# A change to a kernel

A Trainium2 kernel in raw Bass. Each change is traced through the code before it is run; then its result is given, and at the end why.

## The inputs

From the reference program:

~~~python
kernel_name = 'mk_hybrid_d1_jaxref_r8_8ed3bf'
~~~

The reference program's inputs, by name, type and shape:

~~~text
L0_attn_a_hidden_tokens: float32 [2, 2048, 128]
L0_attn_a_W_in: float32 [128, 644]
L0_attn_a_conv_w: float32 [384, 4]
L0_attn_a_conv_b: float32 [384]
L0_attn_a_dt_bias: float32 [4]
L0_attn_a_A_log: float32 [4]
L0_attn_a_D_param: float32 [4]
L0_attn_a_norm_w: float32 [256]
L0_attn_a_W_out: float32 [256, 128]
L0_attn_a_rms_w: float32 [128]
L0_attn_a_mlp_w1: float32 [128, 512]
L0_attn_a_mlp_b1: float32 [512]
L0_attn_a_mlp_w2: float32 [512, 128]
L0_attn_a_mlp_b2: float32 [128]
L0_attn_b_W1: float32 [64, 128]
L0_attn_b_b1: float32 [128]
L0_attn_b_W2: float32 [128, 128]
L0_attn_b_b2: float32 [128]
L0_ffn_weight: float32 [128, 128]
L0_ffn_bias: float32 [128]
~~~

## The kernel

This version passes the check below. Parts that the changes do not touch are left out, as marked.

~~~python
from contextlib import ExitStack
import numpy as np
import concourse.bass as bass
from concourse import mybir
F32 = mybir.dt.float32
I32 = mybir.dt.int32
ALU = mybir.AluOpType
ACT = mybir.ActivationFunctionType
AX_X = mybir.AxisListType.X
P = 128
B, T, D = 2, 2048, 128
C = T // P
S = T // P
# ... lines 14 to 26 left out
def run_steps(eng, count, body):
    body(0, 0)
    body(1, 1)
    with eng.Fori(1, count // 2 - 1) as pair:
# ... lines 31 to 38 left out
class Order:
    def __init__(self, eng, sem):
        self.eng, self.sem, self.value = eng, sem, 0
    def add(self, ins):
        ins.then_inc(self.sem, 1)
        self.value = self.value + 1
    def wait(self, but=0):
        self.eng.wait_ge(self.sem, self.value - but)
    def then(self, ins):
        self.add(ins)
        self.wait()
    def steps(self, count, body):
        start, per = self.value, [None]
        def one(i, u):
# ... lines 53 to 55 left out
            if isinstance(i, int):
                n = self.value - before
                if per[0] is None:
                    per[0] = n
                assert per[0] == n
        run_steps(self.eng, count, one)
        self.value = start + per[0] * count
def build(nc, x, w_in, conv_w, conv_b, dt_bias, a_log, d_param, norm_w, w_out, rms_w, mlp_w1, mlp_b1,
          mlp_w2, mlp_b2, f_w1, f_b1, f_w2, f_b2, q_w, q_b, masks, dft, idft, pos, out):
    ctx = ExitStack()
    with ctx:
# ... lines 67 to 71 left out
        reg_xt = sb("reg_xt", [P, 8192])
# ... lines 73 to 97 left out
        Z = view(reg_zt, 0, "p (k r c) -> p k r c", k=S, r=2, c=B * D)
        TZ = view(reg_xt, 0, "p (k r c) -> p k r c", k=S, r=2, c=B * D)
# ... lines 100 to 122 left out
        XD4 = view(reg_xt, 4096, "p (u n) -> p u n", u=2, n=512)
        QV = view(reg_xt, 5120, "p (u n) -> p u n", u=2, n=512)
        QM = view(reg_xt, 6144, "p (u n) -> p u n", u=2, n=512)
        XQ = view(reg_xt, 7168, "p (u n) -> p u n", u=2, n=512)
# ... lines 127 to 175 left out
        flags = sb("flags", [P, 2])
        qs = sb("qs", [P, 2, 2, 16])
        bank = [ctx.enter_context(nc.psum_tensor(f"bank{n}", [P, 512], F32)) for n in range(8)]
        dve_order, pool_order = sem("dve_order"), sem("pool_order")
# ... lines 180 to 184 left out
        fs_ready, to_turn, turned = sem("fs_ready"), sem("to_turn"), sem("turned")
# ... lines 186 to 214 left out
        v_ready = [sem(f"v{n}_ready") for n in range(2)]
        q_ready = [sem(f"q{n}_ready") for n in range(2)]
        qt_psum = [sem(f"q{n}t_psum") for n in range(2)]
# ... lines 218 to 221 left out
        n3_ready, s1_psum, z_ready, fft_dve, fft_pool, s1i_psum, x3_ready = (
            sem(n) for n in ("n3_ready", "s1_psum", "z_ready", "fft_dve", "fft_pool", "s1i_psum", "x3_ready"))
# ... lines 224 to 226 left out
        def _(sp):
            def row(dst, src):
                return sp.dma_start(dst, src.rearrange("(o n) -> o n", o=1).broadcast_to((P, src.shape[0])))
            for dst, src in ((POS, pos), (FW1[:, :], f_w1), (FB1[:, :], f_b1.rearrange("(p o) -> p o", o=1)),
                             (FW2[:, :], f_w2)):
                sp.dma_start(dst, src).then_inc(ld_filter, 16)
# ... lines 233 to 241 left out
            sp.dma_start(G, dft.rearrange("p (s r k) -> p s r k", s=S, r=2)).then_inc(ld_g0, 16)
            row(ALB[:, :], a_log).then_inc(ld_params, 16)
            row(DPB[:, :], d_param).then_inc(ld_params, 16)
            sp.dma_start(NW[:, :], norm_w.rearrange("(m p) -> p m", p=P), allow_slow_non_contiguous=True).then_inc(ld_params, 16)
            sp.dma_start(WO[:, :, :], w_out.rearrange("(m p) n -> p m n", p=P)).then_inc(ld_params, 16)
            sp.dma_start(RW[:, :], rms_w.rearrange("(p o) -> p o", o=1)).then_inc(ld_params, 16)
            sp.dma_start(W1[:, :], mlp_w1).then_inc(ld_params, 16)
            sp.dma_start(B1[:, :], mlp_b1.rearrange("(m p) -> p m", p=P), allow_slow_non_contiguous=True).then_inc(ld_params, 16)
            sp.dma_start(W2[:, :, :], mlp_w2.rearrange("(m p) n -> p m n", p=P)).then_inc(ld_params, 16)
            row(B2[:, :], mlp_b2).then_inc(ld_params, 16)
            sp.dma_start(QW[:, :], q_w).then_inc(ld_params, 16)
            row(QB[:, :], q_b).then_inc(ld_params, 16)
            sp.wait_ge(ln1_ready, 1)
            for b in range(B):
                sp.dma_start(ln_dram[b].rearrange("c p n -> p c n"), LNN[:, :, b, :]).then_inc(ln_stored, 16)
            sp.wait_ge(ln_stored, 16 * B)
            for b in range(B):
                sp.dma_start(LNP[:, :, b, :],
                             ln_dram[b].rearrange("c p n -> (c p) n").rearrange("(p s) n -> p s n", s=S))\
                    .then_inc(ld_ln, 16)
            sp.wait_ge(fs_ready, 1)
            for b in range(B):
                sp.dma_start(XP[:, :, b, :], x[b].rearrange("(p s) d -> p s d", s=S)).then_inc(ld_xp, 16)
            for i in range(C):
                sp.wait_ge(mo_ready, i + 1)
                for b in range(B):
                    sp.dma_start(MP[i * (P // S):(i + 1) * (P // S), :, b, :],
                                 MO[:, i % 2, b, :]).then_inc(mo_stored[i % 2], 16)
            for b in range(B):
                sp.dma_start(X2[:, :, b, :], x[b].rearrange("(p s) d -> p s d", s=S)).then_inc(ld_x2, 16)
            for u in range(2):
                sp.wait_ge(mo_stored[u], 16 * B * C // 2)
            sp.dma_start(G, dft.rearrange("p (s r k) -> p s r k", s=S, r=2)).then_inc(ld_g, 16)
            sp.dma_start(GI, idft.rearrange("p (s r k) -> p s r k", s=S, r=2)).then_inc(ld_gi, 16)
            out_v = out.rearrange("b (p i s) d -> i b p s d", i=S // 2, s=2)
            def store_out(i, u):
                sp.wait_ge(ffn_done[1], i + 1)
                for b in range(B):
                    sp.dma_start(out_v[i, b, :, :, :],
                                 YO[:, u, :].rearrange("p (s b d) -> p s b d", s=2, b=B)[:, :, b, :])\
                        .then_inc(stored[u], 16)
# ... lines 283 to 301 stand in the diff
        TURNED = [(k, s0) for k in range(1, 4) for s0 in range(1, 4)]
# ... lines 303 to 311 stand in the diff
            else:
                for n, (k, s0) in enumerate(TURNED):
                    order.add(eng.tensor_scalar(tmp[:, n, :, c0:c1], z[:, 4 * k + s0, :, c0:c1],
                                                twiddle(k, s0, sg)[1], None, ALU.mult))
                order.wait()
                if not fused:
                    for k, s0 in TURNED:
                        a = z[:, 4 * k + s0, :, c0:c1]
                        order.add(eng.tensor_scalar(a, a, twiddle(k, s0, sg)[0], None, ALU.mult))
                    order.wait()
            for n, (k, s0) in enumerate(TURNED):
                cs = twiddle(k, s0, sg)[0]
                if helped:
                    eng.wait_ge(turned, before + n + 1)
                for r, op in ((0, ALU.add), (1, ALU.subtract)):
                    a, t = z[:, 4 * k + s0, r, c0:c1], tmp[:, n, 1 - r, c0:c1]
                    if fused:
                        order.add(eng.scalar_tensor_tensor(out=a, in0=a, scalar=cs, in1=t, op0=ALU.mult, op1=op))
                    else:
# ... lines 331 to 337 stand in the diff
            for b in range(B):
                lo, hi = max(c0, b * D), min(c1, (b + 1) * D)
                if lo < hi:
                    parts.append((slice(lo, hi), slice(lo - b * D, hi - b * D)))
            for c, f in parts:
                order.add(eng.tensor_tensor(tmp[:, :, 0, c], a[:, :, 1, c], FS[:, :, 1, f], ALU.mult))
                order.add(eng.tensor_tensor(tmp[:, :, 1, c], a[:, :, 0, c], FS[:, :, 1, f], ALU.mult))
            order.wait()
            for c, f in parts:
                for r in range(2):
                    order.add(eng.tensor_tensor(a[:, :, r, c], a[:, :, r, c], FS[:, :, 0, f], ALU.mult))
            order.wait()
            for c, f in parts:
                order.add(eng.tensor_tensor(dst[:, :, 0, c], a[:, :, 0, c], tmp[:, :, 0, c], ALU.subtract))
                order.add(eng.tensor_tensor(dst[:, :, 1, c], a[:, :, 1, c], tmp[:, :, 1, c], ALU.add))
            order.wait()
        X_SPLIT = B * D - POOL_COLS
        TILES = S // 2
        def stage_of(i, lag):
            return i - lag if 0 <= i - lag < TILES else None
        def rows4(i):
            return reg_xp[:, :].rearrange("p (i k d) -> p i k d", k=4, d=D)[:, i, :, :]
        def inverse_bank(s):
            return bank[s if s < S // 2 else 4 + s % 4]
        def blocks_of(a):
            return a.rearrange("p (n k) -> p n k", k=BLK)
        def wide_blocks(a):
            return a.unsqueeze(2).broadcast_to((P, a.shape[1], BLK))
        @block.gpsimd
        def _(pool):
            order = Order(pool, pool_order)
            def own_instruction():
                pool.wait_ge(consts_ready, 2)
            pool.memset(ONES[:, :], 1.0).then_inc(consts_ready, 1)
            pool.memset(HS[:, :, :], 0.0).then_inc(consts_ready, 1)
            pool.memset(UT[:, 0, :, 0:3], 0.0).then_inc(hist0_ready, 1)
            pool.wait_ge(zf_ready, S // 2)
            dft16(order, ZF, TF, FS, 1, (0, D), False)
            pool.memset(flags[:, 0:1], 0.0).then_inc(fs_ready, 1)
            pool.wait_ge(ld_proj, 16 * N_PROJ)
# ... lines 378 to 423 left out
                    stage(i + 2, u)
            run_steps(pool, C, scan)
            gate(C - 1, 1)
            def h_tail_step(i, u):
                own_instruction()
                pool.wait_ge(h_scaled, i + 1)
                pool.tensor_tensor(MP[:, i + S // 2, :, 0:D], MP[:, i + S // 2, :, 0:D], XP[:, i + S // 2, :, :],
                                   ALU.add).then_inc(h_tail, 1)
            run_steps(pool, S // 2, h_tail_step)
            pool.wait_ge(ld_x2, 16 * B)
            def mlp_residual(j):
                rt = RT[:, j % 2].rearrange("p (s b) d -> p s b d", b=B)
                if 2 * j < S // 2:
                    pool.wait_ge(h_rows, 2 * j + 2)
                else:
                    pool.wait_ge(h_tail, 2 * j + 2 - S // 2)
                if j >= 2:
                    pool.wait_ge(x1_ready, j - 1)
                order.then(pool.tensor_tensor(rt, X2[:, 2 * j:2 * j + 2], MP[:, 2 * j:2 * j + 2, :, 0:D], ALU.add))
                pool.tensor_tensor(RT[:, j % 2], RT[:, j % 2], B2[:, :].unsqueeze(1).broadcast_to((P, 4, D)),
                                   ALU.add).then_inc(rt_ready, 1)
            def quantised(j, n):
                u = j % 2
                pool.wait_ge(v_ready[n], j + 1)
                if j >= 2:
                    pool.wait_ge(qt_psum[n], j - 1)
                order.then(pool.tensor_tensor(QV[:, u, :], QV[:, u, :], QM[:, u, :], ALU.subtract))
                pool.tensor_tensor(blocks_of(XQ[:, u, :]), blocks_of(QV[:, u, :]), wide_blocks(qs[:, u, 0, :]),
                                   ALU.mult).then_inc(q_ready[n], 1)
            def ffn_residual(j, n):
                if j >= 2:
                    pool.wait_ge(ffn_done[n], j - 1)
                pool.tensor_tensor(RQ[:, j % 2, :].rearrange("p (k d) -> p k d", d=D), rows4(j),
                                   QB[:, :].unsqueeze(1).broadcast_to((P, 4, D)), ALU.add).then_inc(res_ready[n], 1)
            for i in range(TILES + 1):
                m, x, q = (stage_of(i, lag) for lag in (0, 1, 2))
                if m is not None:
                    mlp_residual(m)
                if q is not None:
                    quantised(q, 0)
# ... lines 464 to 479 stand in the diff
        def _(dve):
            order = Order(dve, dve_order)
            var_all, ST_all = var, ST
            def rsqrt(v, y, t=st_t[0], beside=lambda k: None):
                order.then(dve.tensor_scalar(t[:, :].bitcast(I32), v[:, :].bitcast(I32), 1, None,
                                             ALU.logical_shift_right))
                order.then(dve.tensor_scalar(y[:, :].bitcast(I32), t[:, :].bitcast(I32), -1.0,
                                             float(0x5f3759df), ALU.mult, ALU.add))
                for _ in range(3):
                    order.add(dve.tensor_tensor(t[:, :], y[:, :], y[:, :], ALU.mult))
                    beside(_)
                    order.wait()
                    order.then(dve.scalar_tensor_tensor(out=t[:, :], in0=t[:, :], scalar=-0.5, in1=v[:, :],
                                                        op0=ALU.mult, op1=ALU.mult))
                    order.then(dve.scalar_tensor_tensor(out=y[:, :], in0=t[:, :], scalar=1.5, in1=y[:, :],
                                                        op0=ALU.add, op1=ALU.mult))
            def moments(m, squares=False, cols=slice(0, 32)):
                a, b, c = (t[:, cols] for t in st_t)
                m, var, ST = m[:, cols], var_all[:, cols], ST_all[:, cols, :]
                order.add(dve.tensor_tensor(a[:, :], ST[:, :, 1], ST[:, :, 4], ALU.add))
                order.add(dve.tensor_tensor(b[:, :], ST[:, :, 1], ST[:, :, 4], ALU.subtract))
                order.then(dve.tensor_tensor(c[:, :], ST[:, :, 2], ST[:, :, 5], ALU.add))
                order.add(dve.tensor_scalar(m[:, :], a[:, :], 0.5, None, ALU.mult))
                order.add(dve.tensor_scalar(c[:, :], c[:, :], 1.0 / D, EPS, ALU.mult, ALU.add))
                order.then(dve.scalar_tensor_tensor(out=b[:, :], in0=b[:, :], scalar=0.25, in1=b[:, :],
                                                    op0=ALU.mult, op1=ALU.mult))
                order.then(dve.tensor_tensor(var[:, :], b[:, :], c[:, :], ALU.add))
                if squares:
                    order.then(dve.tensor_tensor(b[:, :], m[:, :], m[:, :], ALU.mult))
                    order.then(dve.tensor_tensor(var[:, :], var[:, :], b[:, :], ALU.add))
            def quantise(src, v, m, sc, inv, beside=lambda k: None):
                def then(k, ins):
                    order.add(ins)
                    done = order.value
                    beside(k)
                    dve.wait_ge(dve_order, done)
                then(0, dve.tensor_reduce(sc, blocks_of(src), AX_X, ALU.max, apply_absolute_value=True))
                then(1, dve.tensor_scalar(sc, sc, 1.0 / 7.5, 1e-30, ALU.mult, ALU.max))
                then(2, dve.reciprocal(inv, sc))
                then(3, dve.tensor_tensor(blocks_of(v), blocks_of(src), wide_blocks(inv), ALU.mult))
                then(4, dve.tensor_scalar(m.bitcast(I32), v.bitcast(I32), 0x7f800000, None, ALU.bitwise_and))
                then(5, dve.tensor_scalar(m, m, 1.0, 1.5 * 2.0 ** 20, ALU.max, ALU.mult))
                return dve.tensor_tensor(v, v, m, ALU.add)
# ... lines 523 to 532 left out
            order.wait()
            dve.wait_ge(ld_proj, 16 * N_PROJ)
            for k in range(TAPS):
                ins = dve.tensor_tensor(WC[:, k, :], WI[:, 2 * DIN:2 * DIN + 2 * NS], CWB[:, :, k], ALU.mult)
# ... lines 537 to 550 left out
            def conv(i, u):
# ... lines 552 to 560 left out
                for k in range(1, TAPS):
                    for m in range(2):
                        order.wait(1)
                        ins = dve.scalar_tensor_tensor(out=XC[:, u, m], in0=raw(m, k), scalar=CW[:, m, k:k + 1],
# ... lines 565 to 588 left out
            order.then(quantise(QW[:, :], SQ[:, 0, 0:P], SQ[:, 0, P:], qs[:, 0, 0, 0:NB], qs[:, 0, 1, 0:NB]))
            order.then(dve.tensor_tensor(SQ[:, 0, 0:P], SQ[:, 0, 0:P], SQ[:, 0, P:], ALU.subtract))
            dve.tensor_tensor(blocks_of(QW[:, :]), blocks_of(SQ[:, 0, 0:P]), wide_blocks(qs[:, 0, 0, 0:NB]),
                              ALU.mult).then_inc(wq_ready, 1)
            dve.wait_ge(dt_log, 1)
            order.then(dve.scalar_tensor_tensor(out=DT[:, :, :, :], in0=DTR[:, :, :, :], scalar=0.0,
# ... lines 595 to 605 left out
            def operands(i, u):
# ... lines 607 to 616 left out
                for b in range(B):
                    dve.wait_ge(exp_ready, 2 * i + b + 1)
                    ins = dve.tensor_tensor(MT[:, u, b], ES[:, u, b], GM[:, b, :].unsqueeze(1).broadcast_to((P, NH, P)),
                                            ALU.mult)
                ins.then_inc(operands_ready, 1)
            def results(i, u):
# ... lines 623 to 632 left out
                for b in range(B):
                    ins = dve.tensor_tensor(YN[:, u, b], bank[7 - 2 * b][:, 0:256].rearrange("p (h d) -> p h d", d=HD),
# ... lines 635 to 652 left out
            order.then(dve.tensor_scalar(var[:, :], MP[:, :, :, D:D + 1].rearrange("p s b o -> p (s b o)"),
                                         1.0 / DIN, EPS, ALU.mult, ALU.add))
            rsqrt(var, rgate)
            dve.memset(flags[:, 1:2], 0.0).then_inc(rgate_ready, 1)
# ... lines 657 to 661 left out
            def h_step(i, u):
                for b in range(B):
                    ins = dve.scalar_tensor_tensor(out=MP[:, i, b, 0:D], in0=MP[:, i, b, 0:D],
                                                   scalar=col(rgate, i, b), in1=XP[:, i, b, :],
                                                   op0=ALU.mult, op1=ALU.add)
                ins.then_inc(h_rows, 1)
                if reused(i, 1):
                    dve.wait_ge(h_rows, i)
                    row_stats(MP, i - 1)
            run_steps(dve, S // 2, h_step)
            dve.wait_ge(h_rows, S // 2)
            order.then(row_stats(MP, S // 2 - 1))
            moments(mean, squares=True, cols=slice(0, S))
            def tail_stats(s):
                dve.wait_ge(h_tail, s - S // 2 + 1)
                order.add(row_stats(MP, s))
            rsqrt(var[:, 0:S], rstd[:, 0:S], st_t[0][:, 0:S], lambda k: tail_stats(S // 2 + k))
            def hn(j, k):
                if k == 0 and j >= 2:
                    dve.wait_ge(hnt_psum, j - 1)
                ins = dve.tensor_scalar(HN[:, j % 2, k, :], MP[:, 2 * j + k // B, k % B, 0:D],
                                        rstd[:, 4 * j + k:4 * j + k + 1], None, ALU.mult)
                if k == 3:
                    ins.then_inc(hn_ready, 1)
            def mlp_out(j):
                dve.wait_ge(down_ready, j + 1)
                dve.wait_ge(rt_ready, j + 1)
                dve.tensor_tensor(rows4(j), bank[3][:, :].rearrange("p (k d) -> p k d", d=D), RT[:, j % 2], ALU.add)\
                    .then_inc(x1_ready, 1)
            def ffn_out(j):
                dve.wait_ge(ffn_psum[0], j + 1)
                dve.wait_ge(res_ready[0], j + 1)
                dve.tensor_tensor(rows4(j), bank[5][:, :].rearrange("p (k d) -> p k d", d=D),
                                  RQ[:, j % 2, :].rearrange("p (k d) -> p k d", d=D), ALU.add)\
                    .then_inc(ffn_done[0], 1)
            def row_moments(j, done, at, rows):
                dve.wait_ge(done, j + 1)
                for k in rows:
                    ins = dve.bn_stats(ST[:, at + k, :], rows4(j)[:, k, :])
                order.add(ins)
            def quant(j, n, beside=lambda k: None):
                u = j % 2
# ... lines 704 to 711 stand in the diff
            for s in range(S // 2 + 3, S):
                tail_stats(s)
            order.wait()
            moments(mean, squares=True, cols=slice(S, 2 * S))
            rsqrt(var[:, S:], rstd[:, S:], st_t[0][:, S:])
            for i in range(TILES + 3):
                nxt, x, q, f = (stage_of(i, lag) for lag in (-2, 1, 2, 3))
                def beside(k):
                    if x is not None:
                        if k == 0:
                            mlp_out(x)
                        if k in (1, 2):
                            row_moments(x, x1_ready, 0, (2 * k - 2, 2 * k - 1))
                    if f is not None:
                        if k == 3:
                            ffn_out(f)
                        if k in (4, 5):
                            row_moments(f, ffn_done[0], 4, (2 * k - 8, 2 * k - 7))
                if q is not None and q < TILES - 1:
                    quant(q, 0, beside)
                else:
                    for k in range(6):
                        beside(k)
                def hn_beside(k):
                    if nxt is not None:
                        hn(nxt, k)
                if x is None and f is None:
                    for k in range(4):
                        hn_beside(k)
                    continue
                order.wait()
                cols = slice(0 if x is not None else 4, 8 if f is not None else 4)
                nm, rs = rows_nmr[:, i % 2, cols], rows_rstd[:, i % 2, cols]
                moments(mean, cols=cols)
                rsqrt(var[:, cols], rs, st_t[0][:, cols], hn_beside)
                hn_beside(3)
                dve.scalar_tensor_tensor(out=nm, in0=mean[:, cols], scalar=-1.0, in1=rs, op0=ALU.mult, op1=ALU.mult)\
                    .then_inc(rows_ln, 1)
                dve.wait_ge(rows_ln, max(i, 1))
                if f is not None:
                    if f >= 2:
                        dve.wait_ge(s1_psum, 2 * f - 2)
                    for k in range(4):
# ... lines 755 to 769 stand in the diff
                                  XP[:, s, :, :], ALU.add).then_inc(x3_ready, 1)
            def x3_moments(s):
                dve.wait_ge(x3_ready, s + 1)
                for b in range(B):
                    ins = dve.bn_stats(ST[:, 2 * s + b, :], XP[:, s, b, :])
                order.add(ins)
            def factors(cols):
                order.wait()
                moments(mean, cols=cols)
                rsqrt(var[:, cols], rstd[:, cols], st_t[0][:, cols])
                dve.scalar_tensor_tensor(out=nmr[:, cols], in0=mean[:, cols], scalar=-1.0, in1=rstd[:, cols],
                                         op0=ALU.mult, op1=ALU.mult).then_inc(lnq_ready, 1)
            def finish(j):
                u = j % 2
                dve.wait_ge(ffn_psum[1], j + 1)
                dve.wait_ge(res_ready[1], j + 1)
                if j >= 2:
                    dve.wait_ge(stored[u], 8 * B * (j - u))
                dve.tensor_tensor(YO[:, u, :], bank[2 + u][:, :], RQ[:, u, :], ALU.add)\
                    .then_inc(ffn_done[1], 1)
            for s in range(S // 2):
                x3(s)
                if s >= 1:
                    x3_moments(s - 1)
            x3_moments(S // 2 - 1)
            factors(slice(0, S))
            for i in range(TILES + 2):
                q, f = stage_of(i, 0), stage_of(i, 2)
                def beside(k):
                    s = S // 2 + 4 * q + k
                    if k < 4:
                        x3(s)
                    if 1 <= k < 5:
                        x3_moments(s - 1)
                if i == 2:
                    factors(slice(S, 2 * S))
                if q is not None and q < 2:
                    quant(q, 1, beside)
                elif q is not None:
                    quant(q, 1, lambda k: finish(f) if k == 3 else None)
                else:
                    finish(f)
        @block.scalar
        def _(act):
# ... lines 814 to 944 left out
            def xhat(j, n, factors):
                if j >= 2:
                    act.wait_ge(v_ready[n], j - 1)
                for k in range(4):
                    nm, rs = factors(k)
                    ins = act.activation(XD4[:, j % 2, k * D:(k + 1) * D], rows4(j)[:, k, :], ACT.Identity,
                                         bias=nm, scale=rs)
                ins.then_inc(xhat_ready[n], 1)
            def take_q(j, n, src):
                act.wait_ge(qt_psum[n], j + 1)
                if j >= 2:
                    act.wait_ge(ffn_psum[n], j - 1)
                act.activation(XDT[:, j % 2, :], src[:, :], ACT.Copy).then_inc(qt_ready[n], 1)
            def take_z(s):
                act.wait_ge(s1_psum, s + 1)
                act.activation(Z[:, s, :, :].rearrange("p r c -> p (r c)"), bank[6 + s % 2][:, :], ACT.Copy)\
                    .then_inc(z_ready, 1)
            act.wait_ge(rgate_ready, 1)
            def h_scale(i, u):
                for b in range(B):
                    ins = act.activation(MP[:, i + S // 2, b, 0:D], MP[:, i + S // 2, b, 0:D], ACT.Copy,
                                         scale=rgate[:, :].rearrange("p (s b) -> p s b", b=B)[:, i + S // 2, b:b + 1])
                ins.then_inc(h_scaled, 1)
            run_steps(act, S // 2, h_scale)
            take_hnt(0)
            for i in range(TILES + 4):
                m, nxt, x, t, z = (stage_of(i, lag) for lag in (0, -1, 1, 2, 4))
                for f in range(FM):
                    if m is not None:
                        mlp_silu(m, f)
                    if z is not None and f < 2:
                        take_z(2 * z + f)
                if nxt is not None:
                    take_hnt(nxt)
                if x is not None:
                    act.wait_ge(rows_ln, i)
                    xhat(x, 0, lambda k: (rows_nmr[:, i % 2, k:k + 1], rows_rstd[:, i % 2, k:k + 1]))
                if t is not None and t < TILES - 1:
                    take_q(t, 0, bank[4])
                if x == TILES - 1:
                    take_q(x, 0, bank[4])
            c = slice(X_SPLIT, B * D)
            for n_turn, sg in enumerate((1, -1)):
                act.wait_ge(to_turn, n_turn + 1)
                for n, (k, s0) in enumerate(TURNED):
                    cs, sn = twiddle(k, s0, sg)
                    a = Z[:, 4 * k + s0, :, c]
                    act.activation(TZ[:, n, :, c], a, ACT.Copy, scale=sn)
                    act.activation(a, a, ACT.Copy, scale=cs).then_inc(turned, 1)
            for i in range(TILES + 2):
                x, t = stage_of(i, 0), stage_of(i, 2)
                if x is not None:
                    act.wait_ge(lnq_ready, 1 if x < TILES // 2 else 2)
                    xhat(x, 1, lambda k: (nmr[:, 4 * x + k:4 * x + k + 1], rstd[:, 4 * x + k:4 * x + k + 1]))
                if t is not None:
                    take_q(t, 1, bank[t % 2])
        @block.tensor
        def _(pe):
            pe.wait_ge(ld_filter, 16 * N_FILTER)
            for q in range(4):
                pe.matmul(bank[q][:, :], FW1[:, :], POS[:, q * 512:(q + 1) * 512], start=True, stop=True)\
                    .then_inc(f1_ready, 1)
            for q in range(4):
                pe.wait_ge(gelu_ready, q + 1)
                for s in range(4 * q, 4 * q + 4):
                    mm = pe.matmul(bank[4 + q][:, (s % 4) * D:(s % 4 + 1) * D], FHT[:, s * P:(s + 1) * P],
                                   FW2[:, :], start=True, stop=True)
                mm.then_inc(f2_ready, 1)
            pe.wait_ge(ld_g0, 16)
            for q in range(S // 2):
                pe.wait_ge(filt_ready, q // 2 + 1)
                if q >= 4:
                    pe.wait_ge(zf_ready, q - 3)
                for s in (2 * q, 2 * q + 1):
                    for r in range(2):
                        o = (s % 2) * 256 + r * P
                        mm = pe.matmul(bank[q % 4][:, o:o + P], G[:, s, r, :], FILT[:, s, :], start=True, stop=True)
                mm.then_inc(f3_ready, 1)
            pe.wait_ge(ld_proj, 16 * N_PROJ)
            pe.wait_ge(weights_ready, 1)
            pe.wait_ge(zf_ready, S // 2)
            def turn(i, u):
                pe.wait_ge(un_ready, i + 1)
                if reused(i, 1):
                    pe.wait_ge(ut_ready, i)
                for b in range(B):
                    mm = pe.transpose(bank[7][:, b * P:(b + 1) * P], UN[:, u, b, :], IDENT)
                mm.then_inc(unt_ready, 1)
            def project(i, u):
                pe.wait_ge(ut_ready, i + 1)
                if reused(i, 1):
                    pe.wait_ge(z_silu, i)
# ... lines 1037 to 1156 left out
            pe.wait_ge(intra_read, C)
            pe.transpose(bank[7][:, 256:384], QW[:, :], IDENT).then_inc(wqt_ready, 1)
            pe.wait_ge(wdt_ready, 1)
            def hn_turn(j):
                pe.wait_ge(hn_ready, j + 1)
                if j >= 1:
                    pe.wait_ge(hnt_ready, j)
                for k in range(4):
                    mm = pe.transpose(bank[0][:, k * P:(k + 1) * P], HN[:, j % 2, k, :], IDENT)
                mm.then_inc(hnt_psum, 1)
            def up(j):
                pe.wait_ge(hnt_ready, j + 1)
                for f in range(FM):
                    if FM * j + f >= 2:
                        pe.wait_ge(h1_ready, FM * j + f - 1)
                    pe.matmul(bank[1 + f % 2][:, :], W1[:, f * P:(f + 1) * P],
                              HNT[:, :, :].rearrange("p k n -> p (k n)"), start=True, stop=True)\
                        .then_inc(up_ready, 1)
            def down(j):
                pe.wait_ge(h1_ready, FM * (j + 1))
                if j >= 1:
                    pe.wait_ge(x1_ready, j)
                for k in range(4):
                    for f in range(FM):
                        mm = pe.matmul(bank[3][:, k * D:(k + 1) * D], H1T[:, f, k * P:(k + 1) * P], W2[:, f, :],
                                       start=(f == 0), stop=(f == FM - 1))
                mm.then_inc(down_ready, 1)
            def q_turn(j, n, dst, before):
                pe.wait_ge(q_ready[n], j + 1)
                if before > 0:
                    pe.wait_ge(qt_ready[n], before)
                for k in range(4):
                    mm = pe.transpose(dst[:, k * P:(k + 1) * P], XQ[:, j % 2, k * D:(k + 1) * D], IDENT)
                mm.then_inc(qt_psum[n], 1)
            def product(j, n, dst, before):
                pe.wait_ge(qt_ready[n], j + 1)
                if before > 0:
                    pe.wait_ge(ffn_done[n], before)
                for k in range(4):
                    mm = pe.matmul(dst[:, k * D:(k + 1) * D], XDT[:, j % 2, k * P:(k + 1) * P], WDT[:, :],
# ... lines 1197 to 1203 stand in the diff
                    mm = pe.matmul(bank[6 + s % 2][:, r * 256:(r + 1) * 256], G[:, s, r, :], N3[:, s // 2 % 2, s % 2, :],
                                   start=True, stop=True)
                mm.then_inc(s1_psum, 1)
            hn_turn(0)
            pe.wait_ge(ld_g, 16)
            for i in range(TILES + 3):
                m, nxt, q, z = (stage_of(i, lag) for lag in (0, -1, 2, 3))
                if m is not None:
                    up(m)
                if nxt is not None:
                    hn_turn(nxt)
                if m is not None:
                    down(m)
                if q is not None and q < TILES - 1:
                    q_turn(q, 0, bank[4], q)
                if z is not None:
                    first_stage(2 * z)
                    first_stage(2 * z + 1)
                if q is not None and q < TILES - 1:
                    product(q, 0, bank[5], q)
                if i == TILES:
# ... lines 1225 to 1233 stand in the diff
                    mm = pe.matmul(inverse_bank(s)[:, 0:256], GI[:, s, r, :], Z[:, s, r, :], start=(r == 0), stop=(r == 1))
                mm.then_inc(s1i_psum, 1)
            for s in range(S):
                last_stage(s)
            for j in range(TILES):
                q_turn(j, 1, bank[j % 2], j - 1)
                product(j, 1, bank[2 + j % 2], j - 1)
def constants():
    i = np.arange(P)
    masks = np.concatenate([np.eye(P), i[:, None] <= i[None, :], i[:, None] > i[None, :]], axis=1)
    k = i + 0.25
    s = np.arange(S)
    ang = 2 * np.pi * (k[None, None, :] * i[:, None, None] / P + k[None, None, :] * s[None, :, None] / T)
    fwd = np.stack([np.cos(ang), -np.sin(ang)], axis=2)
    inv = np.stack([np.cos(ang), -np.sin(ang)], axis=2).transpose(3, 1, 2, 0) / T
    t = np.arange(T, dtype=np.float32)[:, None]
    div = np.exp(np.arange(0, FQ, 2, dtype=np.float32) * np.float32(-np.log(np.float32(10000.0)) / FQ))
    a = (t * div.astype(np.float32)).astype(np.float32)
    pe = np.zeros((T, FQ))
    pe[:, 0::2], pe[:, 1::2] = np.sin(a.astype(np.float64)), np.cos(a.astype(np.float64))
    pos = pe.reshape(P, S, FQ).transpose(2, 1, 0).reshape(FQ, T)
    f = lambda z: np.ascontiguousarray(z, dtype=np.float32)
    return {"masks": f(masks), "dft": f(fwd.reshape(P, -1)), "idft": f(inv.reshape(P, -1)), "pos": f(pos)}
_INS = ['L0_attn_a_hidden_tokens', 'L0_attn_a_W_in', 'L0_attn_a_conv_w', 'L0_attn_a_conv_b', 'L0_attn_a_dt_bias',
        'L0_attn_a_A_log', 'L0_attn_a_D_param', 'L0_attn_a_norm_w', 'L0_attn_a_W_out', 'L0_attn_a_rms_w',
        'L0_attn_a_mlp_w1', 'L0_attn_a_mlp_b1', 'L0_attn_a_mlp_w2', 'L0_attn_a_mlp_b2', 'L0_attn_b_W1',
        'L0_attn_b_b1', 'L0_attn_b_W2', 'L0_attn_b_b2', 'L0_ffn_weight', 'L0_ffn_bias']
def kernel(**inputs):
    import numpy as _np
    import concourse.bacc as _bacc
    from concourse import mybir as _mybir
    from concourse.bass_utils import run_bass_kernel_spmd as _run
    nc = _bacc.Bacc("TRN2", target_bir_lowering=False, num_devices=1)
    arrays, args = {}, []
    named = [(n, _np.ascontiguousarray(inputs[n])) for n in _INS] + list(constants().items())
    for name, a in named:
        arrays[f"in_{name}_dram"] = a
        args.append(nc.dram_tensor(f"in_{name}_dram", a.shape, _mybir.dt.from_np(a.dtype), kind="ExternalInput").ap())
    args.append(nc.dram_tensor("out_0_dram", (B, T, D), F32, kind="ExternalOutput").ap())
    build(nc, *args)
    r = _run(nc, [arrays], core_ids=[0])
    return r.results[0]["out_0_dram"]
~~~

## The check

Each version is built for the chip and then run in the instruction-level simulator with its race detector on. The run must end, and the outputs must be finite and agree with the reference within bounds. A version can fail by a data race, a semaphore race, a deadlock, NaN or inf, wrong values, a read of memory that it has not written, or a refusal by the build. The simulator fills memory that was never written with NaN and refuses most reads of bytes that still belong to an earlier tile.

## Change 1, to the kernel above

~~~diff
--- before.py
+++ after.py
@@ -283,19 +283,28 @@
             run_steps(sp, S // 2, store_out)
             for u in range(2):
                 sp.wait_ge(stored[u], 16 * B * S // 4)
-        def butterflies(order, ins4, tmp, dst, sg, cols):
+        def butterflies(order, ins4, tmp, dst, sg, cols, arrived=None, block_done=None):
             eng, (c0, c1) = order.eng, cols
             t = [tmp[:, 4 * j:4 * j + 4, :, c0:c1] for j in range(4)]
             d = [dst[:, 4 * j:4 * j + 4, :, c0:c1] for j in range(4)]
-            for j in range(2):
-                order.add(eng.tensor_tensor(t[j], ins4[j], ins4[j + 2], ALU.add))
-                order.add(eng.tensor_tensor(t[2 + j], ins4[j], ins4[j + 2], ALU.subtract))
+            for j, part in ((0, slice(0, 4)), (1, slice(0, 4))) if arrived is None else (
+                    (0, slice(0, 4)), (1, slice(0, 2)), (1, slice(2, 4))):
+                if arrived is not None:
+                    arrived(S // 2 + 4 * j + part.stop)
+                order.add(eng.tensor_tensor(t[j][:, part], ins4[j][:, part], ins4[j + 2][:, part], ALU.add))
+                order.add(eng.tensor_tensor(t[2 + j][:, part], ins4[j][:, part], ins4[j + 2][:, part], ALU.subtract))
             order.wait()
+            up, down = (ALU.add, ALU.subtract) if sg > 0 else (ALU.subtract, ALU.add)
             order.add(eng.tensor_tensor(d[0], t[0], t[1], ALU.add))
+            order.add(eng.tensor_tensor(d[1][:, :, 0], t[2][:, :, 0], t[3][:, :, 1], up))
+            if block_done is not None:
+                order.wait(1)
+                block_done()
+            order.add(eng.tensor_tensor(d[1][:, :, 1], t[2][:, :, 1], t[3][:, :, 0], down))
             order.add(eng.tensor_tensor(d[2], t[0], t[1], ALU.subtract))
-            up, down = (ALU.add, ALU.subtract) if sg > 0 else (ALU.subtract, ALU.add)
-            order.add(eng.tensor_tensor(d[1][:, :, 0], t[2][:, :, 0], t[3][:, :, 1], up))
-            order.add(eng.tensor_tensor(d[1][:, :, 1], t[2][:, :, 1], t[3][:, :, 0], down))
+            if block_done is not None:
+                order.wait(1)
+                block_done()
             order.add(eng.tensor_tensor(d[3][:, :, 0], t[2][:, :, 0], t[3][:, :, 1], down))
             order.add(eng.tensor_tensor(d[3][:, :, 1], t[2][:, :, 1], t[3][:, :, 0], up))
             order.wait()
@@ -303,9 +312,9 @@
         def twiddle(k, s0, sg):
             ang = 2 * np.pi * k * s0 / 16
             return float(np.cos(ang)), sg * float(np.sin(ang))
-        def dft16(order, z, tmp, dst, sg, cols, fused, helped=None):
+        def dft16(order, z, tmp, dst, sg, cols, fused, helped=None, arrived=None, block_done=None):
             eng, (c0, c1) = order.eng, cols
-            butterflies(order, [z[:, 4 * j:4 * j + 4, :, c0:c1] for j in range(4)], tmp, z, sg, cols)
+            butterflies(order, [z[:, 4 * j:4 * j + 4, :, c0:c1] for j in range(4)], tmp, z, sg, cols, arrived)
             if helped:
                 to_turn, turned, before = helped
                 eng.memset(flags[:, 0:1], 0.0).then_inc(to_turn, 1)
@@ -331,7 +340,8 @@
                         order.add(eng.tensor_tensor(a, a, t, op))
             order.wait()
             z4 = z.rearrange("p (k s) r c -> p k s r c", s=4)
-            butterflies(order, [z4[:, :, j, :, c0:c1] for j in range(4)], tmp, dst, sg, cols)
+            butterflies(order, [z4[:, :, j, :, c0:c1] for j in range(4)], tmp, dst, sg, cols,
+                        block_done=block_done)
         def multiply(order, a, tmp, dst, cols):
             eng, (c0, c1) = order.eng, cols
             parts = []
@@ -464,16 +474,17 @@
                 if x is not None:
                     pool.wait_ge(x1_ready, x + 1)
                     ffn_residual(x, 0)
-                if x == TILES - 1:
-                    quantised(x, 0)
-            pool.wait_ge(z_ready, S)
+            pool.wait_ge(qt_psum[0], TILES)
             cols = (X_SPLIT, B * D)
-            dft16(order, Z, TZ, Z, 1, cols, False, (to_turn, turned, 0))
+            dft16(order, Z, TZ, Z, 1, cols, False, (to_turn, turned, 0), lambda n: pool.wait_ge(z_ready, n))
             multiply(order, Z, TZ, Z, cols)
-            dft16(order, Z, TZ, Z, -1, cols, False, (to_turn, turned, len(TURNED)))
-            pool.memset(flags[:, 0:1], 0.0).then_inc(fft_pool, 1)
+            def block_done():
+                pool.memset(flags[:, 0:1], 0.0).then_inc(fft_pool, 1)
+            dft16(order, Z, TZ, Z, -1, cols, False, (to_turn, turned, len(TURNED)), block_done=block_done)
+            block_done()
             for j in range(TILES):
-                quantised(j, 1)
+                if j < TILES - 1:
+                    quantised(j, 1)
                 pool.wait_ge(x3_ready, 2 * j + 2)
                 ffn_residual(j, 1)
         @block.vector
@@ -704,8 +715,15 @@
                 dve.wait_ge(xhat_ready[n], j + 1)
                 if j >= 2:
                     dve.wait_ge(q_ready[n], j - 1)
-                quantise(XD4[:, u, :], QV[:, u, :], QM[:, u, :], qs[:, u, 0, :], qs[:, u, 1, :], beside)\
-                    .then_inc(v_ready[n], 1)
+                v = quantise(XD4[:, u, :], QV[:, u, :], QM[:, u, :], qs[:, u, 0, :], qs[:, u, 1, :], beside)
+                if j < TILES - 1:
+                    v.then_inc(v_ready[n], 1)
+                    return
+                order.then(v)
+                dve.wait_ge(qt_psum[n], j)
+                order.then(dve.tensor_tensor(QV[:, u, :], QV[:, u, :], QM[:, u, :], ALU.subtract))
+                dve.tensor_tensor(blocks_of(XQ[:, u, :]), blocks_of(QV[:, u, :]), wide_blocks(qs[:, u, 0, :]),
+                                  ALU.mult).then_inc(q_ready[n], 1)
             for j in range(2):
                 for k in range(4):
                     hn(j, k)
@@ -755,15 +773,17 @@
                         ins = dve.tensor_scalar(N3[:, f % 2].rearrange("p s (b d) -> p (s b) d", b=B)[:, k, :],
                                                 rows4(f)[:, k, :], rows_rstd[:, i % 2, 4 + k:5 + k],
                                                 rows_nmr[:, i % 2, 4 + k:5 + k], ALU.mult, ALU.add)
-                    ins.then_inc(n3_ready, 1)
+                        if k % B == B - 1:
+                            ins.then_inc(n3_ready, 1)
                 if x == TILES - 1:
                     quant(x, 0)
-            dve.wait_ge(z_ready, S)
             cols = (0, X_SPLIT)
-            dft16(order, Z, TZ, Z, 1, cols, True)
+            dft16(order, Z, TZ, Z, 1, cols, True, arrived=lambda n: dve.wait_ge(z_ready, n))
             multiply(order, Z, TZ, Z, cols)
-            dft16(order, Z, TZ, Z, -1, cols, True)
-            dve.memset(flags[:, 1:2], 0.0).then_inc(fft_dve, 1)
+            def block_done():
+                dve.memset(flags[:, 1:2], 0.0).then_inc(fft_dve, 1)
+            dft16(order, Z, TZ, Z, -1, cols, True, block_done=block_done)
+            block_done()
             def x3(s):
                 dve.wait_ge(s1i_psum, s + 1)
                 dve.tensor_tensor(XP[:, s, :, :], inverse_bank(s)[:, 0:256].rearrange("p (b d) -> p b d", b=B),
@@ -1197,7 +1217,7 @@
                                    start=True, stop=True)
                 mm.then_inc(ffn_psum[n], 1)
             def first_stage(s):
-                pe.wait_ge(n3_ready, s // 2 + 1)
+                pe.wait_ge(n3_ready, s + 1)
                 if s >= 2:
                     pe.wait_ge(z_ready, s - 1)
                 for r in range(2):
@@ -1225,9 +1245,10 @@
                     q_turn(i - 1, 0, bank[4], i - 1)
                     product(i - 1, 0, bank[5], i - 1)
             pe.wait_ge(ld_gi, 16)
-            pe.wait_ge(fft_dve, 1)
-            pe.wait_ge(fft_pool, 1)
             def last_stage(s):
+                if s in (0, S // 4, S // 2):
+                    pe.wait_ge(fft_dve, min(4 * s // S, 2) + 1)
+                    pe.wait_ge(fft_pool, min(4 * s // S, 2) + 1)
                 if s >= S // 2:
                     pe.wait_ge(x3_ready, s - 3)
                 for r in range(2):
~~~

### Trace

1. The diff, in order.
 - `butterflies`: the first pass is split by `part` with an optional `arrived`. The `d` writes are reordered, with two optional `block_done` calls. It touches Z, TZ, and `dve_order`/`pool_order`, and through Pool's filter `dft16` also ZF, TF and FS.
 - `dft16`: passes `arrived` to the first butterflies and `block_done` to the last.
 - Pool: last `quantised(x, 0)` removed; `z_ready >= S` replaced by `qt_psum[0] >= TILES` plus graded waits. `fft_pool` counts three, and the last `quantised(j, 1)` is skipped.
 - DVE `quant`: the last tile also does subtract and multiply into XQ and increments `q_ready[n]`.
 - DVE: `n3_ready` rises twice per tile; graded `z_ready` waits; `fft_dve` counts three.
 - PE: `first_stage` waits `s + 1`; `last_stage` waits for fft counts 1, 2, 3 at s = 0, 4, 8.

2. Do the `arrived` counts cover the rows read? S = 16. j = 0 waits 8+0+4 = 12 and reads rows 0-3 and 8-11. j = 1 with part 0:2 waits 14 and reads rows 4, 5, 12, 13; with part 2:4 it waits 16 and reads the rest. ACT increments `z_ready` once per row in order, so the rows are there. With `arrived` None the parts are whole, as before. `d` writes into Z follow `order.wait()`, hence count 16.

3. Does TZ overwrite live bytes earlier than before? TZ fills all 8192 columns of `reg_xt`, 512 per row: XD4 is rows 8-9, QV 10-11, QM 12-13, XQ 14-15. DVE at count 12 writes rows 0-3 and 8-11. XD4 and QM were consumed by instructions it waited for. QV[:, 1] (row 11) is read by its own last multiply, at DVE i = 8, and the `dve_order` waits of i = 9 and 10 are for VectorE instructions behind that multiply; the write follows the read. XQ rows wait for count 16, and PE's `first_stage(12..15)` stands after `q_turn(7)` at `i == TILES`, so row 15 is free. Pool waits `qt_psum[0] >= 8`, which follows DVE's `q_ready`; those four views are free. What else lies in rows 0-7 is among the left-out lines.

4. Can `q_ready[n]` be met by mixed increments? Pool gives 7 (tiles 0..6), DVE gives the eighth. DVE first has `dve.wait_ge(qt_psum[n], j)` with j = 7; `q_turn(6)` itself waited `q_ready >= 7`. All Pool increments therefore precede the DVE one. XQ[:, 1] was last read by `q_turn(5)`, covered by that count.

5. Does that DVE wait deadlock? Phase 0, DVE i = 8: `quant(6)` then N3 for f = 5, then `quant(7)`. PE at i = 8 needs Pool's `quantised(6)` (v_ready 7, already given) and `qt_ready >= 6`; `q_turn(6)` runs. Then `first_stage(11)` needs n3_ready 12 and z_ready 10 (ACT z = 4 at i = 8), both given; `q_turn(7)` follows. `product(7)` wants `ffn_done[0] >= 7`, given at DVE i = 9. In phase 1, `q_turn(6)` follows `product(5)`, which wants ffn_done[1] 4, from `finish(3)` at i = 5. ACT reaches `take_q(5)` after `xhat(7)`, which wants v_ready 6. No cycle.

6. N3: k = 0..3 map to (s, b), increments at k = 1 and 3, so the count is 2f+2 after tile f. `first_stage(s)` waits s+1: s = 0 waits 1, s = 7 waits 8, s = 15 waits 16. Reuse still waits `s1_psum >= 2f-2`. Consistent.

7. Do the `block_done` counts match the rows of Z? After `d[0]` and `d[1]` r = 0, `order.wait(1)` proves `d[0]`: rows 0-3, count 1. After `d[1]` r = 1 and `d[2]`, `order.wait(1)` proves all of `d[1]`: rows 4-7, count 2. The full wait gives count 3 for rows 8-15. On Pool, each core takes its instructions in order, so counts rise in issue order. PE waits 1 at s = 0, 2 at s = 4, `min(2, 2) + 1` = 3 at s = 8. Z reads are covered. The repeated `flags` memsets are each followed by a wait on a later instruction of the same engine.

8. The old single `fft_pool` also stood for "Pool is finished with TZ". Who relied on that? At count 2, Pool has completed `d[1]`, while `d[2]` may be running and `d[3][:, :, 0]` and `d[3][:, :, 1]` are still to come. Those read `t[2]` and `t[3]`, i.e. TZ rows 8-15, columns X_SPLIT:256 of each r. Row 8 is `reg_xt` 4096..4607.

9. Follow count 2 forward. PE runs `last_stage(4..7)`, which waits only for count 2, and raises `s1i_psum` to 8. DVE, past its own third `block_done`, runs `for s in range(S // 2): x3(s)`, needing `s1i_psum` up to 8 and nothing from Pool. Then come `x3_moments` and `factors(slice(0, S))`, which increments `lnq_ready` to 1.

10. ACT then passes `act.wait_ge(lnq_ready, 1 ...)` for x = 0 and runs `xhat(0, 1, ...)`. For j < 2 there is no `v_ready` wait. It writes `XD4[:, 0, 0:512]` = 4096..4607, the whole of TZ row 8, and x = 1 writes row 9. Is this write ordered after Pool's reads of `t[2]` for `d[3]`? ACT's last link to Pool is `to_turn` count 2, before the final butterflies. The `fft_pool >= 3` wait stands at `last_stage(8)`, later on PE than the increment giving `s1i_psum` 8. `x3(8)`, which would carry it, comes in DVE's `beside(0)` after `xhat_ready`, so it does not hold `xhat(0, 1)`. No path exists. The engines run independent streams, as "Trainium Architecture — The Big Picture" states: without a semaphore, concurrent access to one memory is a hazard.

11. Did the earlier version have the path? There PE waited for fft_pool after all of Pool's DFT before `last_stage(0)`, so every x3 and `lnq_ready` followed Pool's last TZ read. The change cuts that. DVE's QV/QM writes at `then(3)` and `then(4)` follow `x3(8)`, hence count 3, so they are safe; XD4 is the exposed one.

12. Banks: `last_stage(0..7)` starts earlier on banks 0..7, but both engines' count 1 follows z_ready 16 and DVE's `ffn_out(7)`, so the old readers of banks 4-7 are done. s >= 8 still waits `x3_ready >= s - 3`.

13. Weighing: counts, rows and liveness hold. The one fault is ACT's `xhat(0, 1)` and `xhat(1, 1)` writing XD4 over TZ rows 8-9 with nothing ordering them after Pool's `d[3]` reads. The moments and rsqrt chain makes a real overlap in time unlikely, so values may well stay right, but the ordering is absent on every schedule. The forecast is a data race report.

Verdict before the run: it fails with a data race (chance of passing: 15 in 100).

### Result

The version failed with a data race.

~~~text
RaceCondition: Single-core race (core 0)
WRITE(reg_xt) without proper synchronization with prior op READ(reg_xt) which is Pool instruction #263, but this WRITE is only synchronized with Pool instructions through #262.
Prior Instruction I-694 :  PL TensorTensor out=[dt.float32@reg_zt_set+6318:[[8192, 128], [512, 4], [1, 82]]] in=[dt.float32@reg_xt_set+4270:[[8192, 128], [512, 4], [1, 82]], dt.float32@reg_xt_set+6574:[[8192, 128], [512, 4], [1, 82]]] op=AluOpType.add  update:S[pool_order]++1
Current Instruction I-3646 : ACT Activation out=[dt.float32@reg_xt_set+4224:[[8192, 128], [1, 128]]] in=[dt.float32@reg_xp_set+128:[[4096, 128], [1, 128]], dt.float32@nmr_set+1:[[32, 128], [1, 1]], dt.float32@rstd_set+1:[[32, 128], [1, 1]], 0] func=ActivationFunctionType.Identity 
~~~

## Trying a fix

Step 10 found it. Pool #263 is the final `d[3][:, :, 0]`, reading row 8 at 4096 + 174 = 4270. ACT writes 4224, `xhat(0, 1)` with k = 1; k = 0 stops at 4223, below the overlap. ACT needs `fft_pool` count 3 before this loop, covering both XD4 halves.

~~~diff
--- before.py
+++ after.py
@@ -1012,4 +1012,5 @@
                     act.activation(TZ[:, n, :, c], a, ACT.Copy, scale=sn)
                     act.activation(a, a, ACT.Copy, scale=cs).then_inc(turned, 1)
+            act.wait_ge(fft_pool, 3)
             for i in range(TILES + 2):
                 x, t = stage_of(i, 0), stage_of(i, 2)
~~~

Pool's third `fft_pool` increment follows the full `order.wait()` of its last butterflies, so ACT's XD4 writes come after every Pool read of TZ. Pool needs nothing from ACT between the second round of `turned`, which ACT gives before this wait, and its third `fft_pool` increment, so no cycle arises. Three is the final count. The early `last_stage` rows stay. The remaining risk is a later fault in phase 1, such as the mixed `q_ready[1]` increments, whose orders hold on recount. Chance of passing: 88 in 100.

The patched version passed the check.

The run confirms that the wait closes the reported pair and that no second fault showed in the simulator; the patched version was not run on a chip. It cures the fault: the third `fft_pool` increment stands after Pool's last TZ reads. ACT gives up overlapping its first `xhat(j, 1, ...)` calls with that tail, while PE keeps its early rows. A wait before `lnq_ready` in DVE's first `factors` would also do, but would hold DVE.

## Why change 1 failed

The deciding rule is in the Trainium skill's architecture page: engines run in parallel, and unsynchronised access to one memory is a real hazard. Before the change, PE waited ahead of `last_stage(0)` for an `fft_pool` increment that stood after the whole inverse DFT, so that wait protected TZ as well as Z. A chip could be harmed: nothing there keeps ACT from writing rows 8 and 9 of TZ before Pool has read them.

The trace in hindsight. The trace's forecast was right. Steps 8 to 10 decided it. The message settles row 8 only, but the same `d[3]` instructions read rows 8-11, so `xhat(1, 1)` on row 9 lacked the order too, and the new wait covers it.

Step 10 has a false sentence: "ACT's last link to Pool is `to_turn` count 2, before the final butterflies". ACT is also tied to `fft_pool` count 2 through `s1i_psum`, `x3` and `lnq_ready`, as step 9 itself traces and as "through #262" confirms. The missing order to `d[3]` stands. Step 8 is also wrong that `d[2]` may be running at count 2: the memset that gives this count stands behind `d[2]` in Pool's stream, and the message counts Pool's instructions as ordered through #262, the last one before `d[3][:, :, 0]`. Step 3 left rows 0-7 open on left-out lines; the report does not concern them.

To carry over. When one completion signal is split into partial counts so that consumers of the output may start early, check who relied on the old signal to know that the scratch buffer was free. Follow the early count through the other engines to the next writer of any view that shares those bytes.
